# A change to a kernel

A Trainium2 kernel in raw Bass. Each change is traced through the code before it is run; then its result is given, and at the end why.

## The inputs

The reference program's inputs, by name, type and shape:

~~~text
x: float32 [16, 512, 256]
ctx_1024: float32 [16, 1601, 256]
g_xattn: float32 [1]
g_ffn: float32 [1]
L0_xattn_Wq: float32 [256, 256]
L0_xattn_bq: float32 [256]
L0_xattn_Wk: float32 [256, 256]
L0_xattn_bk: float32 [256]
L0_xattn_Wv: float32 [256, 256]
L0_xattn_bv: float32 [256]
L0_xattn_Wo: float32 [256, 256]
L0_xattn_bo: float32 [256]
L0_ffn_router_w: float32 [256, 8]
L0_ffn_w_in: float32 [8, 256, 256]
L0_ffn_b_in: float32 [8, 256]
L0_ffn_w_out: float32 [8, 256, 256]
L0_ffn_b_out: float32 [8, 256]
~~~

## The kernel

This version passes the check below. Parts that the changes do not touch are left out, as marked.

~~~python
from contextlib import ExitStack
import concourse.bass as bass
from concourse import mybir
F32 = mybir.dt.float32
BF16 = mybir.dt.bfloat16
I32 = mybir.dt.int32
U32 = mybir.dt.uint32
ALU = mybir.AluOpType
ACT = mybir.ActivationFunctionType
AX = mybir.AxisListType
P = 128
BATCH, QUERIES, KEYS, DIM = 16, 512, 1601, 256
# ... lines 13 to 17 left out
TILES = QUERIES // P
KCHUNKS = -(-KEYS // P)
LAST_KEYS = KEYS - (KCHUNKS - 1) * P
BANK = 512
KEY_PIECES = [(c, min(c + BANK, KEYS)) for c in range(0, KEYS, BANK)]
# ... lines 23 to 27 left out
CHUNKS = 38
RUNS = [(KEYS * c // CHUNKS, KEYS * (c + 1) // CHUNKS) for c in range(CHUNKS)]
CAND = CHUNKS * 8
FIRST, SECOND = 2, 4
ROUNDS = 4
EXACT = 3e-5
BEFORE_LAST = 3e-4
GENERAL_STEPS = 26
def project_program(nc, x, ctx_t, wq, bq, wk, bk, wv, bv, ident_in, q_parts, k_parts, v_heads):
    with ExitStack() as ctx:
        def sb(name, shape, dt=F32):
            return ctx.enter_context(nc.sbuf_tensor("p_" + name, shape, dt))
        def sem(name):
            return ctx.enter_context(nc.semaphore("p_" + name))
# ... lines 42 to 44 left out
        ct = sb("ctx", [P, 2, HALVES, KEYS])
# ... lines 46 to 61 left out
        kf = sb("kf", [P, HALVES, KEYS])
        kr = sb("kr", [P, HALVES, KEYS])
        ks = sb("ks", [P, 3, HALVES, KEYS], BF16)
# ... lines 65 to 75 left out
        passed, passed_sp = sem("passed"), sem("passed_sp")
# ... lines 77 to 100 left out
        def _(sp):
# ... lines 102 to 108 left out
            def load(b, u, first):
                if not first:
                    sp.wait_ge(normed, TILES * (b - 1))
                    sp.sem_inc(passed_sp, 1)
                    sp.wait_ge(job_made, NJ * (b - 1))
                    sp.sem_inc(passed_sp, 1)
                sp.dma_start(xt[:, u], x[b].rearrange("(t p) d -> p t d", p=P)).then_inc(x_loaded[u], 16)
                sp.dma_start(ct[:, u], ctx_t[b].rearrange("(a p) n -> p a n", p=P)).then_inc(ctx_loaded[u], 16)
            def store(b):
                sp.wait_ge(q_split, b + 1)
                for s in range(3):
                    sp.dma_start(q_parts[s, bass.ds(b * DIM, DIM)].rearrange("(a p) n -> p a n", p=P), qs[:, s]).then_inc(q_stored, 16)
                sp.wait_ge(k_split, b + 1)
                for s in range(3):
                    sp.dma_start(k_parts[s, bass.ds(b * DIM, DIM)].rearrange("(a p) n -> p a n", p=P), ks[:, s]).then_inc(k_stored, 16)
                sp.wait_ge(job_used_dve, dve_jobs * (b + 1))
                sp.dma_start(v_heads[bass.ds(b * HEADS, HEADS)].rearrange("h p c d -> p h c d")[:, :, 0:KCHUNKS - 1], vt[:, :, 0:KCHUNKS - 1]).then_inc(v_stored, 16)
                sp.dma_start(v_heads[bass.ds(b * HEADS, HEADS)].rearrange("h p c d -> p h c d")[0:LAST_KEYS, :, KCHUNKS - 1:], vt[0:LAST_KEYS, :, KCHUNKS - 1:]).then_inc(v_stored, 16)
# ... lines 127 to 139 left out
        def _(pe):
            pe.wait_ge(weights, 16 * 9)
            def pair(g):
                for u in range(2):
                    b = 2 * g + u
                    pe.wait_ge(normed, TILES * (b + 1))
                    for n, job in enumerate(jobs):
# ... lines 147 to 172 left out
                        else:
                            lo, hi = job[1] * P, min(job[1] * P + P, KEYS)
# ... lines 175 to 181 left out
        def _(act):
# ... lines 183 to 188 left out
            def batch(b, last=False):
                for n, job in enumerate(jobs):
                    if job[0] == "k":
# ... lines 192 to 197 left out
                        if (a, c) == (HALVES - 1, len(KEY_PIECES) - 1):
                            if not last:
# ... lines 200 to 216 left out
            batch(BATCH - 1, last=True)
        @block.gpsimd
        def _(pool):
            with pool.Fori(0, BATCH) as b:
                pool.wait_ge(k_high, b + 1)
                pool.wait_ge(k_split, b)
                nc.gpsimd.tensor_tensor(kr[:], kf[:], ks[:, 0], ALU.subtract).then_inc(k_rest, 1)
                pool.wait_ge(q_high, b + 1)
                pool.wait_ge(q_split, b)
                nc.gpsimd.tensor_tensor(qr[:], qf[:], qs[:, 0], ALU.subtract).then_inc(q_rest, 1)
        @block.vector
        def _(dve):
            dve.wait_ge(weights, 16 * 9)
            LINKS = 5 + 2
            def norm(b, u, n_loaded):
                made = [LINKS * b]
                def link(ins):
                    made[0] = made[0] + 1
                    ins.then_inc(chain, 1)
                    dve.wait_ge(chain, made[0])
# ... lines 237 to 240 left out
                dve.sem_inc(passed, 1)
# ... lines 242 to 244 left out
                nc.vector.tensor_scalar(veps[:], moments[:, :, 1], EPS, None, ALU.add).then_inc(stats_done, 1)
                dve.wait_ge(std_done, b + 1)
                link(nc.vector.reciprocal(rstd[:], std[:]))
                link(nc.vector.tensor_tensor(fix[:], rstd[:], rstd[:], ALU.mult))
                link(nc.vector.tensor_tensor(fix[:], fix[:], veps[:], ALU.mult))
                link(nc.vector.tensor_scalar(fix[:], fix[:], -0.5, 1.5, ALU.mult, ALU.add))
                link(nc.vector.tensor_tensor(rstd[:], rstd[:], fix[:], ALU.mult))
                for t in range(TILES):
                    nc.vector.tensor_scalar(xn[:, t], xt[:, u, t], moments[:, t, 0:1], rstd[:, t:t + 1], ALU.subtract, ALU.mult).then_inc(normed, 1)
            def batch(b, u, g, last=False):
# ... lines 255 to 260 left out
                if not last:
                    norm(b + 1, 1 - u, g + 1 + u)
                for n, job in enumerate(jobs):
                    if job[0] == "v":
# ... lines 265 to 269 left out
                        nc.vector.tensor_tensor(vt[0:rows, :, c, :], ring[0:rows, n % RING, 0:DIM].rearrange("p (h d) -> p h d", h=HEADS),
                                                bv_s[0:rows].rearrange("p (h d) -> p h d", h=HEADS), ALU.add).then_inc(job_used_dve, 1)
                for rest, high, mid, split, r, s in ((q_rest, q_high, q_mid, q_split, qr, qs), (k_rest, k_high, k_mid, k_split, kr, ks)):
# ... lines 273 to 275 left out
                    nc.vector.tensor_tensor(s[:, 2], r[:], s[:, 1], ALU.subtract).then_inc(split, 1)
# ... lines 277 to 280 left out
            for u in range(2):
                batch(BATCH - 2 + u, u, BATCH // 2 - 1, last=u == 1)
def attend_program(nc, q_parts, k_parts, v_heads, ident_in, o_parts):
    N = BATCH * HEADS
    U = 6
    SLOTS = 3
    RING = 3
    LAG = 3
    S_PIECES = [(t, lo, min(lo + 2 * BANK, KEYS)) for t in range(TILES) for lo in range(0, KEYS, 2 * BANK)]
    T_PIECES = [range(c, min(c + 2, KCHUNKS)) for c in range(0, KCHUNKS, 2)]
    NS, NT = len(S_PIECES), len(T_PIECES)
    assert (NS + NT) % RING == 0 and U % SLOTS == 0 and U % 2 == 0
# ... lines 293 to 310 left out
    def walk(engine, step):
        for i in range(U):
            step(i, i)
        with engine.Fori(1, N // U) as g:
            for u in range(U):
                step(g * U + u, u)
        for i in range(N // U * U, N + LAG + 1):
            step(i, i % U)
    def has(i, lag):
        return not isinstance(i, int) or 0 <= i - lag < N
    with ExitStack() as ctx:
        def sb(name, shape, dt=F32):
            return ctx.enter_context(nc.sbuf_tensor("a_" + name, shape, dt))
        def sem(name):
            return ctx.enter_context(nc.semaphore("a_" + name))
        ring = ctx.enter_context(nc.psum_tensor("a_ring", [P, RING, 2 * BANK], F32))
        out_ps = ctx.enter_context(nc.psum_tensor("a_out", [P, BANK], F32))
        turn_ps = ctx.enter_context(nc.psum_tensor("a_turn", [P, BANK], F32))
        k_st = sb("k", [P, U, KEYS], BF16)
        q_st = sb("q", [P, U, QUERIES], BF16)
        v_st = sb("v", [P, U, KCHUNKS, HEAD_DIM])
        scores = sb("scores", [P, SLOTS, TILES, KEYS])
        attn = sb("attn", [P, NT, 2 * BANK])
        o_sb = sb("o", [P, 2, QUERIES])
        cand = sb("cand", [P, SLOTS, TILES, CHUNKS, 8])
        junk, junk2 = sb("junk", [P, KEYS]), sb("junk2", [P, KEYS])
        junk_act = sb("junk_act", [P, TILES, CAND])
        junk_act0 = sb("junk_act0", [P, TILES, CHUNKS * SECOND])
        zeros = sb("zeros", [P, 1])
        ident_f = sb("ident_f", [P, P])
# ... lines 341 to 367 stand in the diff
        flag_t = sb("flag_t", [P, 32])
        flag_row = sb("flag_row", [1, 4, 32])
        flag_i = sb("flag_i", [1, 1], I32)
        loaded = [sem(f"loaded{u}") for u in range(U)]
        ident_loaded = sem("ident_loaded")
        setup = sem("setup")
        piece_made = sem("piece_made")
        piece_used = sem("piece_used")
        products = sem("products")
# ... lines 377 to 389 stand in the diff
        tau_split = sem("tau_split")
        pool_chain = sem("pool_chain")
        tau_turned = sem("tau_turned")
        tau_in_q = sem("tau_in_q")
# ... lines 394 to 401 stand in the diff
        def _(sp):
            sp.dma_start(ident_f[:], ident_in).then_inc(ident_loaded, 16)
            def load(i, u):
                for parts, st, run in ((K_PARTS, k_st, k_parts), (Q_PARTS, q_st, q_parts)):
                    for n, s in enumerate(parts):
                        sp.dma_start(st[n * HEAD_DIM:(n + 1) * HEAD_DIM, u], run[s, bass.ds(i * HEAD_DIM, HEAD_DIM)]).then_inc(loaded[u], 16)
                sp.dma_start(v_st[:, u, 0:KCHUNKS - 1], v_heads[i][:, 0:KCHUNKS - 1]).then_inc(loaded[u], 16)
                sp.dma_start(v_st[0:LAST_KEYS, u, KCHUNKS - 1:], v_heads[i][0:LAST_KEYS, KCHUNKS - 1:]).then_inc(loaded[u], 16)
            def store(i, u):
                sp.wait_ge(out_copied, i + 1)
                for s in range(4):
                    sp.dma_start(o_parts[s, bass.ds(i * HEAD_DIM, HEAD_DIM)], o_sb[32 * s:32 * s + HEAD_DIM, u % 2]).then_inc(out_stored[u % 2], 16)
            for i in range(U):
                load(i, i)
            with sp.Fori(0, N // U - 1) as g:
                for u in range(U):
                    i = g * U + u
                    store(i, u)
                    sp.wait_ge(products, NT * (i + 1))
                    load(i + U, u)
            for i in range((N // U - 1) * U, N):
                if i + U < N:
                    sp.wait_ge(products, NT * (i + 1))
                    load(i + U, i % U)
                store(i, i % U)
            for slot_stored in out_stored:
                sp.wait_ge(slot_stored, 64 * N // 2)
        @block.tensor
        def _(pe):
            pe.wait_ge(setup, SETUP)
# ... lines 432 to 443 left out
            def count_bad(i):
                pe.wait_ge(bad_ready, i + 1)
                nc.tensor.matmul(turn_ps[0:1, 0:TILES], ones[:], bad[:], start=True, stop=True).then_inc(bad_counted, 1)
            def turn_tau(i):
# ... lines 448 to 452 left out
                mm.then_inc(tau_turned, 1)
            def step(i, u, g):
                do_s, do_t = has(i, 0), has(i, LAG)
                ut = (u - LAG) % U
# ... lines 457 to 460 left out
                for part, own in enumerate(order):
# ... lines 462 to 472 left out
                            for c in range(lo, hi, BANK):
                                w = min(BANK, hi - c)
                                mm = nc.tensor.matmul(at[:, c - lo:c - lo + w], q_st[0:SCORE_ROWS, u, t * P:(t + 1) * P], k_st[0:SCORE_ROWS, u, c:c + w], start=True, stop=True)
                        else:
                            for m, c in enumerate(T_PIECES[n]):
                                rows = P if c < KCHUNKS - 1 else LAST_KEYS
                                mm = nc.tensor.matmul(at[0:rows, m * BANK:(m + 1) * BANK], k_st[0:SCORE_ROWS + TAU_ROWS, ut, c * P:c * P + rows],
                                                      q_st[0:SCORE_ROWS + TAU_ROWS, ut], start=True, stop=True)
                        mm.then_inc(piece_made, 1)
                    if part == 0:
                        if has(i, LAG + 1):
                            last = NT - 1
                            p = next(p for o in groups(has(i, 1), has(i, LAG + 1)) for kd, n, p in o if (kd, n) == ("t", last))
                            multiply(i - LAG - 1, last, (ut - 1) % U, before_prev(i) + p)
                    else:
                        for kd, n, p in order[part - 1]:
                            if kd == "t":
                                multiply(i - LAG, n, ut, before(i) + p)
                    if part == 2 and has(i, 2):
                        count_bad(i - 2)
            for i in range(U):
                step(i, i, 0)
            with pe.Fori(1, N // U) as g:
                for u in range(U):
                    step(g * U + u, u, g)
            for i in range(N // U * U, N + LAG + 1):
                step(i, i % U, i // U)
        @block.scalar
# ... lines 501 to 510 stand in the diff
                                               bias=ntau[:, u % 2, t:t + 1], accum_out=excess[:, u % 2, r, t:t + 1])
                ins.then_inc(excess_made, 1)
            def step(i, u):
                do_s, do_t = has(i, 0), has(i, LAG)
                ut = (u - LAG) % U
                if do_s and (not isinstance(i, int) or i >= SLOTS):
                    act.wait_ge(settled, i - SLOTS + 1)
                turn_at = ("s", 1) if do_s else ("t", 0)
                for g, own in enumerate(groups(do_s, do_t)):
                    for kind, n, place in own:
                        seq = before(i) + place
                        at = ring[:, slot(i, place)]
                        if (kind, n) == turn_at and do_t:
                            act.wait_ge(tau_turned, i - LAG + 1)
                            nc.scalar.copy(q_st[SCORE_ROWS:SCORE_ROWS + TAU_ROWS, ut], turn_ps[SCORE_ROWS:SCORE_ROWS + TAU_ROWS]).then_inc(tau_in_q, 1)
                        if kind == "t" and (not isinstance(i, int) or i > LAG):
                            act.wait_ge(products, NT * (i - LAG - 1) + n + 1)
                        act.wait_ge(piece_made, seq + 1)
                        if kind == "s":
                            t, lo, hi = S_PIECES[n]
                            nc.scalar.copy(scores[:, u % SLOTS, t, lo:hi], at[:, 0:hi - lo]).then_inc(piece_used, 1)
                        else:
                            rows = P if T_PIECES[n][-1] < KCHUNKS - 1 else LAST_KEYS
                            w = len(T_PIECES[n]) * BANK
                            nc.scalar.activation(attn[0:rows, n, 0:w], at[0:rows, 0:w], ACT.Relu).then_inc(piece_used, 1)
                    if g == 0 and has(i, LAG + 1):
                        o_slot = (u - LAG - 1) % 2
                        act.wait_ge(products, NT * (i - LAG))
                        if not isinstance(i, int) or i > LAG + 2:
# ... lines 540 to 546 stand in the diff
        @block.vector
        def _(dve):
# ... lines 549 to 555 stand in the diff
            nc.vector.memset(flag[:], 0.0).then_inc(chain, 1)
            dve.wait_ge(ident_loaded, 16)
            nc.vector.tensor_copy(ident[:], ident_f[:]).then_inc(setup, 1)
            dve.wait_ge(setup, SETUP)
            dve.wait_ge(chain, 1)
            unsettled = dve.alloc_register("unsettled")
            bits = dve.alloc_register("bits")
            steps_left = dve.alloc_register("steps_left")
            V = nc.vector
            def view(tile, values, width, n):
                flat = tile[:, n * width:(n + 1) * width]
                return flat.rearrange("p (a b) -> p a b", a=CHUNKS) if len(values.shape) == 3 else flat
            def zeros_like(values):
                return (zeros[:].unsqueeze(2) if len(values.shape) == 3 else zeros[:]).broadcast_to(list(values.shape))
# ... lines 570 to 638 stand in the diff
                return i * (FIRST_LINKS + LAST_LINKS) + (1 - FIRST_LINKS - 2 * LAST_LINKS)
            def general_path(sc, nt, lead):
                dve.sem_clear(general)
                links = [0]
                def link(ins):
                    links[0] += 1
                    ins.then_inc(general, 1)
                    dve.wait_ge(general, links[0])
                def mark(ins):
                    links[0] += 1
                    ins.then_inc(general, 1)
                every = zeros[:].broadcast_to([P, KEYS])
                mark(V.scalar_tensor_tensor(out=junk[:], in0=sc, scalar=nt, in1=every, op0=ALU.add, op1=ALU.max, accum_out=g_excess[:]))
                link(V.scalar_tensor_tensor(out=junk2[:], in0=sc, scalar=nt, in1=every, op0=ALU.add, op1=ALU.is_gt, accum_out=g_count[:]))
                link(V.tensor_scalar(g_count[:], g_count[:], 1.0, None, ALU.max))
                mark(V.reciprocal(g_count[:], g_count[:]))
                link(V.tensor_scalar(g_over1[:], g_excess[:], 1.0, None, ALU.subtract))
                mark(V.tensor_tensor(g_miss[:], g_over1[:], g_over1[:], ALU.mult))
                link(V.tensor_tensor(g_move[:], g_over1[:], g_count[:], ALU.mult))
                link(V.tensor_scalar(flag[:, 0:1], g_miss[:], EXACT ** 2, None, ALU.is_gt))
                link(V.tensor_tensor(nt, nt, g_move[:], ALU.subtract))
                mark(V.scalar_tensor_tensor(out=nt, in0=lead, scalar=1.0, in1=nt, op0=ALU.add, op1=ALU.min))
                link(V.transpose(flag_t[:], flag[:]))
                mark(V.scalar_tensor_tensor(out=nt, in0=lead, scalar=1.0 / KEYS, in1=nt, op0=ALU.add, op1=ALU.max))
                for q in range(P // 32):
                    ins = V.tensor_copy(flag_row[:, q], flag_t[32 * q:32 * q + 1])
                link(ins)
                with nc.allow_low_precision(reason="counts up to 128 are exact as integers"):
                    link(V.tensor_reduce(flag_i[:], flag_row[:], AX.XY, ALU.add))
                dve.reg_load(unsettled, flag_i[:])
                dve.reg_sub(steps_left, steps_left, 1)
                dve.reg_mul(unsettled, unsettled, steps_left)
            def settle(i, u, link):
                dve.wait_ge(bad_counted, i + 1)
                yield from link(V.scalar_tensor_tensor(out=tile_bits[:], in0=turn_ps[0:1, 0:TILES], scalar=1.0, in1=weigh[0:1], op0=ALU.min, op1=ALU.mult, accum_out=bit_sum[:]))
                yield from link(V.tensor_copy(bad_bits[:], bit_sum[:]))
                dve.sem_inc(passed, 1)
                yield
                yield
                dve.reg_load(bits, bad_bits[:])
# ... lines 679 to 685 stand in the diff
                        with dve.While(lambda: dve.snap(unsettled) > 0):
                            general_path(sc, nt, lead)
                dve.sem_inc(settled, 1)
            def step(i, u):
                made = [links_before(i)]
                def link(ins):
                    made[0] = made[0] + 1
                    ins.then_inc(chain, 1)
                    own = made[0]
                    yield
                    dve.wait_ge(chain, own)
                def beside(t):
                    last, prev = (u - 2) % U, (u - 1) % U
# ... lines 699 to 714 stand in the diff
                        yield from slope(i - 1, prev, link)
                    dve.sem_inc(passed, 1)
                for t in range(TILES):
                    side = beside(t)
                    if has(i, 0):
                        dve.wait_ge(piece_used, before(i) + score_place(2 * t + 1, has(i, LAG)) + 1)
                        dve.sem_inc(passed, 1)
                        for c, (lo, hi) in enumerate(RUNS):
                            ins = V.max(cand[:, u % SLOTS, t, c], scores[:, u % SLOTS, t, lo:hi])
                            if c % 2:
                                next(side, None)
                        if t == TILES - 1:
                            ins.then_inc(cand_made, 1)
                    for _ in side:
                        pass
            walk(dve, step)
        @block.gpsimd
# ... lines 732 to 738 stand in the diff
                return i * (FIRST_LINKS + LAST_LINKS) - FIRST_LINKS - 2 * LAST_LINKS
            def step(i, u):
                made = [links_before(i)]
                def link(ins):
                    made[0] = made[0] + 1
# ... lines 744 to 793 stand in the diff
        def sb(name, shape, dt=F32):
            return ctx.enter_context(nc.sbuf_tensor("e_" + name, shape, dt))
        def sem(name):
            return ctx.enter_context(nc.semaphore("e_" + name))
        def ps(name, banks):
            return ctx.enter_context(nc.psum_tensor("e_" + name, [P, banks, BANK], F32))
        hid_ps = ps("hid_ps", 4)
        y_ps = ps("y_ps", 2)
        turn_ps = ps("turn_ps", 2)
        p_tile = [turn_ps[:, t // 2, (t % 2) * DIM:(t % 2 + 1) * DIM] for t in range(TILES)]
        y_tile = [y_ps[:, t // 2, (t % 2) * DIM:(t % 2 + 1) * DIM] for t in range(TILES)]
        win_s = sb("w_in", [P, EXPERTS, HALVES, HIDDEN])
        wout_s = sb("w_out", [P, EXPERTS, HALVES, DIM])
        bin_s = sb("b_in", [P, EXPERTS, HALVES])
        bout_s = sb("b_out", [EXPERTS, DIM])
        wo_s = sb("wo", [P, HALVES, DIM])
        wr_s = sb("router", [P, HALVES, EXPERTS])
        bo_s = sb("bo", [P, DIM])
        ident = sb("ident", [P, P])
        g_s = sb("g", [P, 2])
        gates = sb("gates", [P, 2])
        places = sb("places", [P, EXPERTS])
        places_i = sb("places_i", [P, EXPERTS], I32)
        x_s = sb("x", [P, TILES, DIM])
        o_s = sb("o", [P, HALVES, 4, QUERIES])
        osum = sb("osum", [P, HALVES, QUERIES])
        x2_s = sb("x2", [P, 2, TILES, DIM])
        stats = sb("stats", [P, TILES, 6])
# ... lines 822 to 863 left out
        passed = sem("passed")
# ... lines 865 to 869 left out
        def _(sp):
# ... lines 871 to 882 left out
            with sp.Fori(0, BATCH) as b:
                sp.wait_ge(x2_done, TILES * b)
                sp.dma_start(x_s[:], x[b].rearrange("(t p) d -> p t d", p=P)).then_inc(x_loaded, 16)
                for s in range(4):
                    sp.dma_start(o_s[:, :, s], o_parts[s, bass.ds(b * DIM, DIM)].rearrange("(a p) n -> p a n", p=P)).then_inc(o_loaded, 16)
# ... lines 888 to 894 left out
        def walk(engine, prepare, experts, stages):
            def batch(b, u, last=False):
                experts(b, u, (lambda k: None) if last else (lambda k: prepare(b + 1, 1 - u, k)))
# ... lines 898 to 959 left out
        def _(act):
            act.wait_ge(weights, 16 * LOADS)
            nc.scalar.activation(gates[:], g_s[:], ACT.Tanh).then_inc(g_tanh, 1)
            def prepare(b, u, k):
# ... lines 964 to 966 left out
                else:
                    act.wait_ge(best_done, b + 1)
                    for t in range(TILES):
                        ins = nc.scalar.activation(prob[:, t], logits[:, t], ACT.Exp, bias=nbest[:, t:t + 1], accum_out=mass[:, t:t + 1])
# ... lines 971 to 983 left out
        def _(dve):
# ... lines 985 to 989 left out
            V.tensor_scalar(bo_s[:], bo_s[:], gates[:, 0:1], None, ALU.mult).then_inc(consts, 1)
            dve.wait_ge(consts, 2)
            STAGE_LINKS = [2 + 1, 2, 5, 0, 1 + 2 + 4, 2]
            def prepare(b, u, k):
                made = [b * sum(STAGE_LINKS) + sum(STAGE_LINKS[:k])]
                x2, xnt, gate = x2_s[:, u], xnt_s[:, u], gate_s[:, u]
                def link(ins):
                    made[0] = made[0] + 1
                    ins.then_inc(chain, 1)
                    dve.wait_ge(chain, made[0])
                if k == 0:
                    dve.wait_ge(o_loaded, 64 * (b + 1))
                    link(V.tensor_tensor(osum[:], o_s[:, :, 0], o_s[:, :, 1], ALU.add))
                    link(V.tensor_tensor(osum[:], osum[:], o_s[:, :, 2], ALU.add))
                    V.tensor_tensor(osum[:], osum[:], o_s[:, :, 3], ALU.add).then_inc(o_summed, 1)
                    dve.wait_ge(x_loaded, 16 * (b + 1))
                    for t in range(TILES):
                        ins = V.tensor_tensor(x2[:, t], x_s[:, t], bo_s[:], ALU.add)
                    link(ins)
                elif k == 1:
                    dve.wait_ge(projected, b + 1)
                    for t in range(TILES):
                        V.scalar_tensor_tensor(out=x2[:, t], in0=p_tile[t], scalar=gates[:, 0:1], in1=x2[:, t], op0=ALU.mult, op1=ALU.add).then_inc(x2_done, 1)
# ... lines 1013 to 1016 left out
                    dve.sem_inc(passed, 1)
# ... lines 1018 to 1020 left out
                    V.tensor_scalar(veps[:], moments[:, :, 1], EPS, None, ALU.add).then_inc(stats_done, 1)
                elif k == 2:
                    dve.wait_ge(std_done, b + 1)
                    link(V.reciprocal(rstd[:], std[:]))
                    link(V.tensor_tensor(fix[:], rstd[:], rstd[:], ALU.mult))
                    link(V.tensor_tensor(fix[:], fix[:], veps[:], ALU.mult))
                    link(V.tensor_scalar(fix[:], fix[:], -0.5, 1.5, ALU.mult, ALU.add))
                    link(V.tensor_tensor(rstd[:], rstd[:], fix[:], ALU.mult))
                    for t in range(TILES):
                        V.tensor_scalar(xn[:, t], x2[:, t], moments[:, t, 0:1], rstd[:, t:t + 1], ALU.subtract, ALU.mult).then_inc(normed, 1)
# ... lines 1031 to 1034 left out
                elif k == 4:
                    dve.wait_ge(routed, b + 1)
                    link(V.tensor_copy(logits[:], turn_ps[:, 0, 0:TILES * EXPERTS].rearrange("p (t e) -> p t e", t=TILES)))
                    dve.sem_inc(passed, 1)
# ... lines 1039 to 1041 left out
                    V.tensor_scalar(nbest[:], best[:, :, 0], -1.0, None, ALU.mult).then_inc(best_done, 1)
# ... lines 1043 to 1049 left out
                    link(V.tensor_tensor(pick[:], pick[:], pick2[:], ALU.add))
                else:
                    dve.wait_ge(exp_done, b + 1)
                    link(V.reciprocal(rmass[:], mass[:]))
                    link(V.tensor_tensor(pick[:], pick[:], prob[:], ALU.mult))
                    V.tensor_tensor(gate, pick[:], rmass[:].unsqueeze(2).broadcast_to([P, TILES, EXPERTS]), ALU.mult).then_inc(gate_done, 1)
            def experts(b, u, stage):
# ... lines 1057 to 1063 left out
                for e in range(EXPERTS):
                    dve.wait_ge(y_made, EXPERTS * b + e + 1)
                    dve.wait_ge(y_used, (EXPERTS + 1) * b + e + 1)
                    for t in range(TILES):
                        ins = V.scalar_tensor_tensor(out=acc[:, t], in0=y_tile[t], scalar=gate_s[:, u, t, e:e + 1], in1=acc[:, t], op0=ALU.mult, op1=ALU.add)
# ... lines 1069 to 1073 left out
                for t in range(TILES):
                    V.scalar_tensor_tensor(out=res[:, t], in0=acc[:, t], scalar=gates[:, 1:2], in1=x2_s[:, u, t], op0=ALU.mult, op1=ALU.add).then_inc(finished, 1)
            walk(dve, prepare, experts, 6)
def program(nc, x, ctx_t, ident, g_xattn, g_ffn, wq, bq, wk, bk, wv, bv, wo, bo, router_w, w_in, b_in, w_out, b_out, out):
    q_parts = nc.dram_tensor("q_parts", (3, BATCH * DIM, QUERIES), BF16).ap()
    k_parts = nc.dram_tensor("k_parts", (3, BATCH * DIM, KEYS), BF16).ap()
# ... lines 1080 to 1087 left out
def kernel(**inputs):
    import numpy as np
    import concourse.bacc as bacc
    from concourse.bass_utils import run_bass_kernel_spmd
# ... lines 1092 to 1104 left out
~~~

## The check

Each version is built for the chip and then run in the instruction-level simulator with its race detector on. The run must end, and the outputs must be finite and agree with the reference within bounds. A version can fail by a data race, a semaphore race, a deadlock, NaN or inf, wrong values, a read of memory that it has not written, or a refusal by the build. The simulator fills memory that was never written with NaN and refuses most reads of bytes that still belong to an earlier tile. The race detector takes semaphore waits and drains, with what follows from them, as order. Queue order serves between TensorE's matmuls and transposes, except in the row-tile case below; on another engine it does not order a compute instruction's write after an earlier compute instruction's read, whatever the distance. It also counts as data races, when nothing orders them, two engines on one PSUM bank and 32-partition quadrant, reads included; two matmuls from different row tiles of one tiling mode into one bank and quadrant; and two Pool instructions in which different Q7 cores both read or both write the same 16 partitions, the cores being counted from each operand's start partition. A wait on an engine's compute instruction covers its earlier compute instructions. Most reads of SBUF or PSUM bytes last written under another tensor's name are refused, padding included.

## Change 1, to the kernel above

~~~diff
--- before.py
+++ after.py
@@ -341,27 +341,26 @@
         ident = sb("ident", [P, P], BF16)
         ones = sb("ones", [P, 1], BF16)
         ntau = sb("ntau", [P, 2, TILES])
-        ntop = sb("ntop", [P, 2, TILES])
+        tops = sb("tops", [P, 2, 2, TILES])
         excess = sb("excess", [P, 2, ROUNDS, TILES])
         own_excess = sb("own_excess", [P, TILES])
         count = sb("count", [P, TILES])
-        model = sb("model", [P, TILES])
-        inv = sb("inv", [P, 2, TILES])
-        move = sb("move", [P, 2, TILES])
+        count4 = sb("count4", [P, TILES])
+        per_count = sb("per_count", [P, 2, TILES])
         w1, w2, w3 = (sb(n, [P, TILES]) for n in ("w1", "w2", "w3"))
-        per_count = sb("per_count", [P, TILES])
-        e_plus1, e_bound = sb("e_plus1", [P, TILES]), sb("e_bound", [P, TILES])
+        over, bend, newton, depth = (sb(n, [P, TILES]) for n in ("over", "bend", "newton", "depth"))
+        model, move, inv = (sb(n, [P, TILES]) for n in ("model", "move", "inv"))
+        weight, per_fall = sb("weight", [P, TILES]), sb("per_fall", [P, TILES])
+        cut_off, far_off = sb("cut_off", [P, TILES]), sb("far_off", [P, TILES])
+        e_bound = sb("e_bound", [P, TILES])
         square = sb("square", [P, TILES])
         fall = sb("fall", [P, TILES])
-        miss = sb("miss", [P, TILES])
-        unit = sb("unit", [P, TILES])
         bad = sb("bad", [P, TILES], BF16)
         weigh = sb("weigh", [P, TILES])
         tile_bits = sb("tile_bits", [1, TILES])
         bit_sum = sb("bit_sum", [1, 1])
         bad_bits = sb("bad_bits", [1, 1], I32)
         g_excess, g_count, g_over1, g_miss, g_move = (sb(n, [P, 1]) for n in ("g_excess", "g_count", "g_over1", "g_miss", "g_move"))
-        over1 = sb("over1", [P, TILES])
         rest = sb("rest", [P, TILES])
         split = sb("split", [P, TILES, TAU_ROWS], BF16)
         flag = sb("flag", [P, 32])
@@ -377,13 +376,12 @@
         out_copied = sem("out_copied")
         out_stored = [sem("out_stored0"), sem("out_stored1")]
         cand_made = sem("cand_made")
+        guessed = sem("guessed")
+        counted = sem("counted")
         tau_tried = sem("tau_tried")
-        tau_tried_last = sem("tau_tried_last")
-        model_made = sem("model_made")
+        excess_made = sem("excess_made")
         fall_made = sem("fall_made")
         inv_made = sem("inv_made")
-        stepped = sem("stepped")
-        excess_made = sem("excess_made")
         bad_ready = sem("bad_ready")
         bad_counted = sem("bad_counted")
         settled = sem("settled")
@@ -394,8 +392,7 @@
         chain = sem("chain")
         passed, passed_pool = sem("passed"), sem("passed_pool")
         general = sem("general")
-        SETUP = 6 + TILES
-        FIRST_ROUNDS = 3
+        SETUP = 5 + TILES
         LOADS = len(K_PARTS) + len(Q_PARTS) + 2
         block = ctx.enter_context(nc.Block())
         @block.sync
@@ -501,10 +498,10 @@
         def _(act):
             act.wait_ge(setup, SETUP)
             def measure_excess(i, u, r):
-                if r < FIRST_ROUNDS:
-                    act.wait_ge(tau_tried, FIRST_ROUNDS * i + r + 1)
+                if r == 0:
+                    act.wait_ge(guessed, i + 1)
                 else:
-                    act.wait_ge(tau_tried_last, (ROUNDS - FIRST_ROUNDS) * i + r - FIRST_ROUNDS + 1)
+                    act.wait_ge(tau_tried, (ROUNDS - 1) * i + r)
                 for t in range(TILES):
                     w, into = (SECOND, junk_act0) if r == 0 else (8, junk_act)
                     ins = nc.scalar.activation(into[:, t].rearrange("p (a b) -> p a b", a=CHUNKS), cand[:, u % SLOTS, t, :, 0:w], ACT.Relu,
@@ -540,7 +537,7 @@
                             act.wait_ge(out_stored[o_slot], 32 * (i - LAG - 1 - o_slot))
                         nc.scalar.copy(o_sb[:, o_slot], out_ps[:]).then_inc(out_copied, 1)
                     if g == 0 and has(i, 2):
-                        measure_excess(i - 2, (u - 2) % U, FIRST_ROUNDS)
+                        measure_excess(i - 2, (u - 2) % U, ROUNDS - 1)
                     if g > 0 and has(i, 1):
                         measure_excess(i - 1, (u - 1) % U, g - 1)
             walk(act, step)
@@ -549,7 +546,6 @@
             nc.vector.memset(k_st[SCORE_ROWS:SCORE_ROWS + TAU_ROWS], 1.0).then_inc(setup, 1)
             nc.vector.memset(ones[:], 1.0).then_inc(setup, 1)
             nc.vector.memset(zeros[:], 0.0).then_inc(setup, 1)
-            nc.vector.memset(unit[:], 1.0).then_inc(setup, 1)
             for t in range(TILES):
                 nc.vector.memset(weigh[:, t:t + 1], 2.0 ** t).then_inc(setup, 1)
             nc.vector.memset(out_ps[:], 0.0).then_inc(setup, 1)
@@ -570,69 +566,40 @@
             def measure_own(t, values, width, nt):
                 return V.scalar_tensor_tensor(out=view(junk, values, width, TILES + t), in0=values, scalar=nt[:, t:t + 1], in1=zeros_like(values), op0=ALU.add, op1=ALU.max,
                                               accum_out=own_excess[:, t:t + 1])
-            def measure_count(t, values, width, nt):
+            def measure_count(t, values, width, nt, into):
                 return V.scalar_tensor_tensor(out=view(junk, values, width, t), in0=values, scalar=nt[:, t:t + 1], in1=zeros_like(values), op0=ALU.add, op1=ALU.is_gt,
-                                              accum_out=count[:, t:t + 1])
-            def guess(link, e, nt, recip):
-                V.scalar_tensor_tensor(out=w2[:], in0=e, scalar=1.0, in1=e, op0=ALU.subtract, op1=ALU.mult)
-                yield from link(V.tensor_scalar(w1[:], e, 1.0, None, ALU.add))
-                yield from link(V.scalar_tensor_tensor(out=w1[:], in0=count[:], scalar=1.0, in1=w1[:], op0=ALU.max, op1=ALU.mult))
-                yield from link(V.reciprocal(recip, w1[:]))
-                yield from link(V.scalar_tensor_tensor(out=w3[:], in0=w2[:], scalar=-2.0, in1=recip, op0=ALU.mult, op1=ALU.mult))
-                yield from link(V.tensor_tensor(nt, nt, w3[:], ALU.add))
+                                              accum_out=into)
             def start(i, u, link):
                 c, nt = cand[:, u % SLOTS], ntau[:, u % 2]
                 if not isinstance(i, int) or i >= 2:
                     dve.wait_ge(tau_split, i - 1)
                     dve.sem_inc(passed, 1)
-                V.tensor_reduce(ntop[:, u % 2], c[:, :, :, 0], AX.X, ALU.max, negate=True)
+                V.tensor_reduce(tops[:, u % 2].rearrange("p r t -> p t r"), c[:, :, :, 0:8:7].rearrange("p t c r -> p t r c"), AX.X, ALU.max, negate=True)
                 yield from link(V.tensor_reduce(w1[:], c[:, :, :, 0], AX.X, ALU.add))
                 yield from link(V.tensor_scalar(nt, w1[:], -1.0 / CHUNKS, None, ALU.mult))
                 for t in range(TILES):
                     measure_own(t, c[:, t, :, 0:FIRST], CHUNKS * FIRST, nt)
-                    ins = measure_count(t, c[:, t, :, 0:FIRST], CHUNKS * FIRST, nt)
+                    ins = measure_count(t, c[:, t, :, 0:FIRST], CHUNKS * FIRST, nt, count[:, t:t + 1])
                 yield from link(ins)
-                yield from guess(link, own_excess[:], nt, w1[:])
-                for t in range(TILES):
-                    ins = measure_count(t, c[:, t, :, 0:SECOND], CHUNKS * SECOND, nt)
-                ins.then_inc(tau_tried, 1)
-                dve.wait_ge(tau_tried, FIRST_ROUNDS * i + 1)
-            def second(i, u, link):
-                e, nt = excess[:, u % 2, 0], ntau[:, u % 2]
-                dve.wait_ge(excess_made, ROUNDS * i + 1)
-                yield from guess(link, e, nt, per_count[:])
-                yield from link(V.scalar_tensor_tensor(out=nt, in0=ntop[:, u % 2], scalar=1.0, in1=nt, op0=ALU.add, op1=ALU.min))
-                V.scalar_tensor_tensor(out=nt, in0=ntop[:, u % 2], scalar=1.0 / KEYS, in1=nt, op0=ALU.add, op1=ALU.max).then_inc(tau_tried, 1)
-                dve.wait_ge(tau_tried, FIRST_ROUNDS * i + 2)
-            def third(i, u, link):
-                e, nt, mv = excess[:, u % 2, 1], ntau[:, u % 2], move[:, u % 2]
-                dve.wait_ge(excess_made, ROUNDS * i + 2)
-                dve.sem_inc(passed, 1)
-                dve.wait_ge(model_made, i + 1)
+                e = own_excess[:]
+                V.scalar_tensor_tensor(out=w2[:], in0=e, scalar=1.0, in1=e, op0=ALU.subtract, op1=ALU.mult)
                 yield from link(V.tensor_scalar(w1[:], e, 1.0, None, ALU.add))
+                yield from link(V.scalar_tensor_tensor(out=w1[:], in0=count[:], scalar=1.0, in1=w1[:], op0=ALU.max, op1=ALU.mult))
                 yield from link(V.reciprocal(w1[:], w1[:]))
-                yield from link(V.scalar_tensor_tensor(out=w2[:], in0=e, scalar=1.0, in1=model[:], op0=ALU.subtract, op1=ALU.mult))
-                yield from link(V.scalar_tensor_tensor(out=mv, in0=w2[:], scalar=2.0, in1=w1[:], op0=ALU.mult, op1=ALU.mult))
-                V.tensor_tensor(nt, nt, mv, ALU.subtract).then_inc(tau_tried, 1)
-                dve.wait_ge(tau_tried, FIRST_ROUNDS * i + 3)
+                yield from link(V.scalar_tensor_tensor(out=w3[:], in0=w2[:], scalar=-2.0, in1=w1[:], op0=ALU.mult, op1=ALU.mult))
+                V.tensor_tensor(nt, nt, w3[:], ALU.add).then_inc(guessed, 1)
+                yield
+                dve.wait_ge(guessed, i + 1)
+                for t in range(TILES):
+                    ins = measure_count(t, c[:, t, :, 0:SECOND], CHUNKS * SECOND, nt, count4[:, t:t + 1])
+                yield from link(ins)
+                yield from link(V.tensor_scalar(count4[:], count4[:], 1.0, None, ALU.max))
+                V.reciprocal(per_count[:, u % 2], count4[:]).then_inc(counted, 1)
             def slope(i, u, link):
-                iv = inv[:, u % 2]
                 dve.wait_ge(fall_made, i + 1)
                 yield from link(V.tensor_scalar(w1[:], fall[:], 1e-30, None, ALU.max))
-                yield from link(V.reciprocal(w1[:], w1[:]))
-                yield from link(V.tensor_tensor(w1[:], w1[:], square[:], ALU.mult))
-                yield from link(V.scalar_tensor_tensor(out=w1[:], in0=model[:], scalar=0.5, in1=w1[:], op0=ALU.mult, op1=ALU.max))
-                V.scalar_tensor_tensor(out=iv, in0=model[:], scalar=2.0, in1=w1[:], op0=ALU.mult, op1=ALU.min).then_inc(inv_made, 1)
-                dve.wait_ge(inv_made, i + 1)
-            def judge(i, u, link):
-                yield from link(V.tensor_reduce(w1[:], cand[:, u % SLOTS, :, :, 7], AX.X, ALU.max))
-                dve.wait_ge(stepped, i + 1)
-                yield from link(V.tensor_tensor(w1[:], w1[:], ntau[:, u % 2], ALU.add))
-                yield from link(V.tensor_scalar(w1[:], w1[:], 0.0, None, ALU.is_gt))
-                V.scalar_tensor_tensor(out=bad[:], in0=miss[:], scalar=BEFORE_LAST ** 2, in1=w1[:], op0=ALU.is_gt, op1=ALU.max).then_inc(bad_ready, 1)
-                dve.wait_ge(bad_ready, i + 1)
-            FIRST_LINKS = (2 + 1 + 5) + (5 + 1) + 4 + 4
-            LAST_LINKS = 3 + 2
+                V.reciprocal(per_fall[:], w1[:]).then_inc(inv_made, 1)
+            FIRST_LINKS, LAST_LINKS = 2 + 1 + 4 + 2 + 1, 2
             def links_before(i):
                 if isinstance(i, int):
                     return 1 + FIRST_LINKS * min(max(0, i - 1), N) + LAST_LINKS * min(max(0, i - 2), N)
@@ -679,7 +646,7 @@
                 with dve.If(dve.snap(bits) > 0):
                     with dve.Fori(0, TILES) as t:
                         sc = scores[:, u % SLOTS, bass.ds(t, 1)].rearrange("p a b -> p (a b)")
-                        nt, lead = ntau[:, u % 2, bass.ds(t, 1)], ntop[:, u % 2, bass.ds(t, 1)]
+                        nt, lead = ntau[:, u % 2, bass.ds(t, 1)], tops[:, u % 2, 0, bass.ds(t, 1)]
                         dve.reg_alu(unsettled, bits, 1, ALU.bitwise_and)
                         dve.reg_alu(bits, bits, 1, ALU.logical_shift_right)
                         dve.reg_mov(steps_left, GENERAL_STEPS + 1)
@@ -699,16 +666,6 @@
                     if t == 0 and has(i, 1):
                         dve.wait_ge(cand_made, i)
                         yield from start(i - 1, prev, link)
-                    if t == 1:
-                        yield
-                        yield
-                        yield
-                    if t == 1 and has(i, 1):
-                        yield from second(i - 1, prev, link)
-                    if t == 1 and has(i, 2):
-                        yield from judge(i - 2, last, link)
-                    if t == 2 and has(i, 1):
-                        yield from third(i - 1, prev, link)
                     if t == 2 and has(i, 2):
                         yield from settle(i - 2, last, link)
                     if t == 3 and has(i, 1):
@@ -732,7 +689,7 @@
         def _(pool):
             pool.wait_ge(setup, SETUP)
             G = nc.gpsimd
-            FIRST_LINKS, LAST_LINKS = 3 + 1 + 2, 3 + 3
+            FIRST_LINKS, LAST_LINKS = 5 + 3 + 7, 4 + 3
             def links_before(i):
                 if isinstance(i, int):
                     return FIRST_LINKS * min(max(0, i - 1), N) + LAST_LINKS * min(max(0, i - 2), N)
@@ -744,50 +701,82 @@
                     ins.then_inc(pool_chain, 1)
                     pool.wait_ge(pool_chain, made[0])
                     pool.sem_inc(passed_pool, 1)
-                def newton(i, u, r):
-                    nt, mv = ntau[:, u % 2], move[:, u % 2]
-                    if r == FIRST_ROUNDS - 1:
-                        pool.wait_ge(inv_made, i + 1)
-                    else:
-                        pool.wait_ge(excess_made, ROUNDS * i + r + 1)
+                def last_step(i, u):
+                    nt = ntau[:, u % 2]
+                    pool.wait_ge(excess_made, ROUNDS * i + ROUNDS)
                     pool.sem_inc(passed_pool, 1)
-                    link(G.tensor_tensor(over1[:], excess[:, u % 2, r], unit[:], ALU.subtract))
-                    link(G.tensor_tensor(mv, over1[:], inv[:, u % 2], ALU.mult))
-                    if r < ROUNDS - 1:
-                        G.tensor_tensor(nt, nt, mv, ALU.subtract).then_inc(tau_tried_last, 1)
-                        pool.wait_ge(tau_tried_last, (ROUNDS - FIRST_ROUNDS) * i + r - FIRST_ROUNDS + 2)
-                        pool.sem_inc(passed_pool, 1)
-                    else:
-                        link(G.tensor_tensor(nt, nt, mv, ALU.subtract))
-                        G.tensor_tensor(miss[:], over1[:], over1[:], ALU.mult).then_inc(stepped, 1)
-                if has(i, 2):
-                    newton(i - 2, (u - 2) % U, 3)
-                if has(i, 1):
-                    e = excess[:, (u - 1) % 2]
-                    pool.wait_ge(tau_tried, FIRST_ROUNDS * (i - 1) + 2)
+                    link(G.tensor_scalar(over[:], excess[:, u % 2, ROUNDS - 1], -1.0, None, ALU.add))
+                    G.tensor_tensor(far_off[:], over[:], over[:], ALU.mult)
+                    link(G.tensor_tensor(move[:], over[:], inv[:], ALU.mult))
+                    G.tensor_scalar(far_off[:], far_off[:], BEFORE_LAST ** 2, None, ALU.is_gt)
+                    link(G.tensor_tensor(nt, nt, move[:], ALU.subtract))
+                    link(G.tensor_tensor(cut_off[:], tops[:, u % 2, 1], nt, ALU.subtract))
+                    link(G.tensor_scalar(cut_off[:], cut_off[:], 0.0, None, ALU.is_lt))
+                    G.tensor_tensor(bad[:], cut_off[:], far_off[:], ALU.add).then_inc(bad_ready, 1)
+                def second(i, u):
+                    e, nt, ntop = excess[:, u % 2, 0], ntau[:, u % 2], tops[:, u % 2, 0]
+                    pool.wait_ge(guessed, i + 1)
                     pool.sem_inc(passed_pool, 1)
-                    link(G.tensor_tensor(e_plus1[:], e[:, 0], unit[:], ALU.add))
-                    link(G.tensor_tensor(e_plus1[:], e_plus1[:], per_count[:], ALU.mult))
+                    G.tensor_tensor(depth[:], nt, ntop, ALU.subtract)
+                    pool.wait_ge(counted, i + 1)
+                    pool.sem_inc(passed_pool, 1)
+                    pool.wait_ge(excess_made, ROUNDS * i + 1)
+                    pool.sem_inc(passed_pool, 1)
+                    link(G.tensor_scalar(over[:], e, 3.0, -1.0, ALU.min, ALU.add))
+                    G.tensor_tensor(newton[:], over[:], per_count[:, u % 2], ALU.mult)
+                    link(G.tensor_scalar(bend[:], over[:], -0.25, 0.5, ALU.mult, ALU.add))
+                    G.tensor_tensor(depth[:], depth[:], newton[:], ALU.subtract)
+                    link(G.tensor_tensor(bend[:], bend[:], over[:], ALU.mult))
+                    link(G.tensor_tensor(bend[:], bend[:], newton[:], ALU.mult))
+                    link(G.tensor_tensor(depth[:], depth[:], bend[:], ALU.subtract))
+                    link(G.tensor_scalar(depth[:], depth[:], 1.0 / KEYS, 1.0, ALU.max, ALU.min))
+                    G.tensor_tensor(nt, depth[:], ntop, ALU.add).then_inc(tau_tried, 1)
+                def third(i, u):
+                    e, nt = excess[:, u % 2], ntau[:, u % 2]
                     link(G.tensor_scalar(e_bound[:], e[:, 0], 0.25, 4.0, ALU.max, ALU.min))
-                    G.tensor_tensor(model[:], e_bound[:], e_plus1[:], ALU.mult).then_inc(model_made, 1)
-                if has(i, 2):
-                    nt = ntau[:, (u - 2) % 2]
-                    pool.wait_ge(settled, i - 1)
+                    G.tensor_tensor(model[:], e_bound[:], per_count[:, u % 2], ALU.mult)
+                    pool.wait_ge(excess_made, ROUNDS * i + 2)
                     pool.sem_inc(passed_pool, 1)
-                    pool.wait_ge(tau_turned, i - 2)
+                    link(G.tensor_scalar(over[:], e[:, 1], 1.5, -1.0, ALU.min, ALU.add))
+                    G.tensor_scalar(bend[:], over[:], -0.5, 1.0, ALU.mult, ALU.add)
+                    link(G.tensor_tensor(newton[:], over[:], model[:], ALU.mult))
+                    link(G.tensor_tensor(move[:], newton[:], bend[:], ALU.mult))
+                    G.tensor_tensor(nt, nt, move[:], ALU.subtract).then_inc(tau_tried, 1)
+                    G.tensor_tensor(weight[:], move[:], model[:], ALU.mult)
+                    G.tensor_tensor(square[:], move[:], move[:], ALU.mult)
+                def slope(i, u):
+                    e, nt = excess[:, u % 2], ntau[:, u % 2]
+                    pool.wait_ge(excess_made, ROUNDS * i + 3)
+                    pool.sem_inc(passed_pool, 1)
+                    link(G.tensor_tensor(fall[:], e[:, 1], e[:, 2], ALU.subtract))
+                    G.tensor_tensor(fall[:], fall[:], weight[:], ALU.mult).then_inc(fall_made, 1)
+                    G.tensor_scalar(over[:], e[:, 2], -1.0, None, ALU.add)
+                    pool.wait_ge(inv_made, i + 1)
+                    pool.sem_inc(passed_pool, 1)
+                    link(G.tensor_tensor(inv[:], square[:], per_fall[:], ALU.mult))
+                    link(G.tensor_scalar(inv[:], inv[:], 0.5, 2.0, ALU.max, ALU.min))
+                    link(G.tensor_tensor(inv[:], inv[:], model[:], ALU.mult))
+                    link(G.tensor_tensor(move[:], over[:], inv[:], ALU.mult))
+                    G.tensor_tensor(nt, nt, move[:], ALU.subtract).then_inc(tau_tried, 1)
+                def divide_up(i, u):
+                    nt = ntau[:, u % 2]
+                    pool.wait_ge(settled, i + 1)
+                    pool.sem_inc(passed_pool, 1)
+                    pool.wait_ge(tau_turned, i)
                     pool.sem_inc(passed_pool, 1)
                     link(G.tensor_copy(split[:, :, 0], nt))
                     link(G.tensor_tensor(rest[:], nt, split[:, :, 0], ALU.subtract))
                     link(G.tensor_copy(split[:, :, 1], rest[:]))
                     G.tensor_tensor(split[:, :, 2], rest[:], split[:, :, 1], ALU.subtract).then_inc(tau_split, 1)
+                if has(i, 2):
+                    last_step(i - 2, (u - 2) % U)
                 if has(i, 1):
-                    mv = move[:, (u - 1) % 2]
-                    pool.wait_ge(excess_made, ROUNDS * (i - 1) + 3)
-                    pool.sem_inc(passed_pool, 1)
-                    G.tensor_tensor(square[:], mv, mv, ALU.mult)
-                    link(G.tensor_tensor(fall[:], e[:, 1], e[:, 2], ALU.subtract))
-                    G.tensor_tensor(fall[:], fall[:], mv, ALU.mult).then_inc(fall_made, 1)
-                    newton(i - 1, (u - 1) % U, 2)
+                    second(i - 1, (u - 1) % U)
+                    third(i - 1, (u - 1) % U)
+                if has(i, 2):
+                    divide_up(i - 2, (u - 2) % U)
+                if has(i, 1):
+                    slope(i - 1, (u - 1) % U)
             walk(pool, step)
 def experts_program(nc, x, g_attn, g_ffn, wo, bo, o_parts, router_w, w_in, b_in, w_out, b_out, ident_in, out):
     with ExitStack() as ctx:
~~~

### Trace

1. The hunks, in order.
 - Buffers: `ntop` becomes `tops [P,2,2,TILES]`. `count4`, a two-slot `per_count`, `over`, `bend`, `newton`, `depth`, `weight`, `per_fall`, `cut_off` and `far_off` appear. `model`, `move` and `inv` become single `[P,TILES]` tensors. `unit`, `miss`, `over1` and `e_plus1` go.
 - Semaphores: `guessed` and `counted` are new; `tau_tried_last`, `model_made` and `stepped` go.
 - `SETUP` drops from 6 to 5 plus `TILES`, and the `unit` memset goes.
 - ScalarE: round 0 waits on `guessed`, later rounds on `tau_tried`.
 - VectorE: `start` is rewritten; `second`, `third` and `judge` go; `slope` is shortened; `FIRST_LINKS, LAST_LINKS` change.
 - `settle`: `lead` is read from `tops[:, u % 2, 0]`.
 - `beside` loses the `t == 1` and `third` parts.
 - Pool: `last_step`, `second`, `third`, `slope` and `divide_up` are new, with `FIRST_LINKS, LAST_LINKS = 5 + 3 + 7, 4 + 3`.

2. Setup and space. One memset with a `setup` increment leaves, and `SETUP` falls by one, so the total still matches. The new tensors are a few dozen bytes per partition; no space sum is needed.

3. ScalarE waits. Pool increments `tau_tried` in `second`, `third` and `slope`, three per job. For job j, rounds 1, 2 and 3 wait for 3j+1, 3j+2 and 3j+3, since `(ROUNDS - 1) * i + r` has ROUNDS = 4. Job 0 gives 1, 2, 3 and job 1 gives 4, 5, 6. The single incrementing engine issues them in that order. Round 0 waits `guessed >= j + 1`, raised once per job on VectorE. The counts agree.

4. VectorE link count. In `start` the links are: `w1` reduce, `nt`, first count, `w1` plus one, `w1` times count, reciprocal, `w3`, `count4`, `count4` max. That is 9. `slope` has 1, so FIRST is 10 and `2 + 1 + 4 + 2 + 1` is 10. `settle` links `tile_bits` and `bad_bits`, 2, equal to LAST. With `links_before(2) = 1 + 10`, step 1 (which runs `start(0)` and `slope(0)`) ends at 1 + 10. The count closes.

5. VectorE reuse: does `slope` leave its last reciprocal reading `w1` while the next `start` rewrites `w1`? The reciprocal is issued at the second `next(side, None)` of `t == 3`, at c = 3. The last `V.max` of that tile, c = 37, carries `cand_made`. The next `start` is preceded by `dve.wait_ge(cand_made, i)`, which covers earlier VectorE instructions. The same wait covers `count4`, read by the unlinked `V.reciprocal(per_count[:, u % 2], count4[:])`.

6. Slots of `tops`, `per_count` and `ntau`. `start(j)` rewrites slot j % 2, last used by job j−2. It waits `tau_split >= j - 1`, which is raised by `divide_up(j-2)`. On Pool that follows `last_step(j-2)` and job j−2's `second`, `third` and `slope`, and it waits for `settled`. The `general_path` reads of `lead` precede `settled`. Closed.

7. Deadlock: can the engines circle? In step i, `start(i-1)` finishes within tile 0 (10 yields against 19 calls of `next`), so `guessed` and `counted` do not depend on later tiles. Pool's `second` and `third` need rounds 0 and 1 only; `divide_up(i-2)` needs `settle(i-2)`; `slope(i-1)` follows, and VectorE's `slope` at `t == 3` needs `fall_made`, after its own `settle` at `t == 2`. No cycle appears in the printed lines.

8. Pool link count, first part. `second`: `over`, `bend`, `bend * over`, `bend * newton`, `depth - bend`, `depth` clipped: 6. `third`: `e_bound`, `over`, `newton`, `move`: 4. `slope`: `fall`, `inv`, `inv` clipped, `inv * model`, `move`: 5. The total is 15, and `5 + 3 + 7` is 15, so the split differs but the sum holds.

9. Pool link count, second part. `last_step` links: `over`, `move`, `nt - move`, `cut_off` difference, `cut_off` comparison. That is 5. `divide_up` links `split[:, :, 0]`, `rest`, `split[:, :, 1]`: 3. The total is 8, while `LAST_LINKS` is `4 + 3` = 7. Is one of those five perhaps a plain call? Each of `link(G.tensor_scalar(over...`, `link(G.tensor_tensor(move...`, `link(G.tensor_tensor(nt...`, `link(G.tensor_tensor(cut_off...` and `link(G.tensor_scalar(cut_off...` is wrapped; only the two `far_off` operations and `bad` are plain. The constant is one short.

10. Running `made`. Step 1: `links_before(1) = 0`, 15 links, semaphore at 15. Step 2: `links_before(2) = 15`, then 5 + 10 + 3 + 5 = 23 links, semaphore at 38, and the waits are exact. Step 3: `links_before(3) = 15 * 2 + 7 = 37`. The first link, `over` of `last_step(1)`, makes the semaphore 39 on completion but its wait is for 38. That value was already reached by the last link of step 2, so the wait covers nothing of the new instruction. Steps 0 to 5 are static, so this occurs before the loop.

11. Consequence in step 3. `G.tensor_scalar(over[:], ...)` writes `over`; the next Pool instructions, `far_off = over * over` and `move = over * inv`, read it with no wait that includes the write. Every later link of the step likewise waits for the link before it. `nt - move` then reads `move` while the wait covers only `over`. The Trainium skill's page "GPSIMD Engine Reference" says completion gates only what waits on the instruction's semaphore and does not hold back the next Pool instruction. The intervening `sem_inc(passed_pool, 1)` is not a wait on that completion.

12. Could another wait supply the order? Between `over` and `move` in `last_step` there is no other wait. In step i the shortfall is i − 2: at step 10 the waits are eight links late, so writes after earlier reads also lose cover. `second` rewrites `depth` and `bend` by links alone, for example `bend` read by `bend * over` then overwritten, with stale waits. In-place chains such as `link(G.tensor_tensor(bend[:], bend[:], over[:], ALU.mult))` then depend on queue order, which does not serve a write after a read there.

13. Other kinds of failure. The sole incrementer of `pool_chain` is Pool and waits are never too high, so there is no hang and no foreign increment to confuse a wait. New operands are SBUF float32, legal for Pool, and `bad` is a bf16 SBUF output. Values 0, 1 and 2 in `bad` pass the `min` with 1.0 in `settle`.

14. Forecast. The short link constant is certain on every schedule and starts at Pool step 3. The first thing met should be unordered accesses on Pool to `over`, `move` and their companions: a data race.

Verdict before the run: it fails with a data race (chance of passing: 4 in 100).

### Result

The version failed with a data race.

~~~text
RaceCondition: Single-core race (core 0)
READ(a_over) without proper synchronization with prior op WRITE(a_over) which is Pool instruction #120, but this READ is only synchronized with Pool instructions through #119.
Prior Instruction I-9619 :  PL TensorScalarPtr out=[dt.float32@a_over_set:[[4, 128], [1, 4]]] in=[dt.float32@a_excess_set+28:[[32, 128], [1, 4]], -1] op0=AluOpType.add reverse0=False op1=AluOpType.bypass reverse1=False apply_transpose=False is_tensor_scalar_addr=False is_scalar_tensor_tensor=False is_tensor_tensor_scan=False negate_second_output=False  update:S[a_pool_chain]++1
Current Instruction I-9622 :  PL TensorTensor out=[dt.float32@a_far_off_set:[[4, 128], [1, 4]]] in=[dt.float32@a_over_set:[[4, 128], [1, 4]], dt.float32@a_over_set:[[4, 128], [1, 4]]] op=AluOpType.mult 
  Fi
~~~

## Trying a fix

Steps 9 to 11 found this: I-9619, Pool #120, is the linked `over` write in `last_step(1)`; I-9622 is the `far_off` read, covered only through #119. The printed message breaks off at "Fi". Five needed links require `LAST_LINKS = 5 + 3`; removing one would uncover a dependency.

~~~diff
--- before.py
+++ after.py
@@ -690,5 +690,5 @@
             pool.wait_ge(setup, SETUP)
             G = nc.gpsimd
-            FIRST_LINKS, LAST_LINKS = 5 + 3 + 7, 4 + 3
+            FIRST_LINKS, LAST_LINKS = 5 + 3 + 7, 5 + 3
             def links_before(i):
                 if isinstance(i, int):
~~~

Pool step 3 now starts at 38, exactly where step 2 ends, and both the loop and tail formulas gain 23 per full step. Each link therefore waits for its own instruction, covering `over`, `move`, `bend` and `depth`. VectorE's count is already 10 + 2. No space or increment is added. A hidden second race or wrong values from the rewritten steps remain possible, but the printed handoffs of `ntau`, `per_count` and `inv` close. Chance of passing: 92 in 100.

The patched version passed the check.

The run confirms that the one-number patch clears the race, and no second fault shows in the simulator; it was not run on a chip. It cures the fault: each Pool link again waits for its own increment. It adds no order beyond what the helper was written to give, and gives up no part of the change. `FIRST_LINKS` needs no mending, since its sum of 15 is right.

## Why change 1 failed

The deciding rule comes from the check and the code: a wait orders only what its value requires, and `link` takes that value from `links_before`, not from the semaphore. Before the change the Pool constant was exact: three links in `newton` and three in the split of `nt` matched `3 + 3`.

For the chip it is unclear. The Trainium skill's page "GPSIMD Engine Reference" warns of a read of partitions that a different Q7 core wrote in the preceding instruction, while these tiles all start at partition 0.

The trace in hindsight. Steps 9 to 11 decided it, and their counts hold.

Step 1 is false in "`model`, `move` and `inv` become single": `model` was already `[P, TILES]`; only `move` and `inv` shrink. Step 2 is false in "a few dozen bytes per partition": the newly named tensors hold 64 + 16 + 64 + 32 + 32 = 208 data bytes, still harmless.

Step 11 leans on the skill page's warning, which concerns a different core's partitions; the checker's verdict does not need that. The patched version ends with no race or deadlock reported, so the outcomes of the slot and deadlock checks in steps 6 and 7 hold in the simulator.

To carry over. When a change adds or moves instructions under a counted link helper, recount the wrapped calls per iteration against the constant that computes later wait values, and follow the count into the iteration after the first full one; here that is step 3. A constant that is too small lets a wait pass before the linked instruction is done: what depends on that instruction alone through this wait is then unordered, which is a race, and the low wait by itself does not hang.
